# A change to a kernel

A Trainium2 kernel in raw Bass. Each change is traced through the code before it is run; then its result is given, and at the end why.

## The inputs

From the reference program:

~~~python
kernel_name = 'mk_macaron_d1_jaxref_r8_a9ba8a'
_drawn_inputs = setup_inputs
def setup_inputs(seed: int=0):
    np.random.seed(seed)
    _w = jnp.asarray
    def _L0_attn_setup():
        import jax, jax.numpy as jnp
        import numpy as np
        NUM_HEADS = 16
        key = jax.random.key(seed)
        x = jax.random.normal(key, (4, 256, 128), dtype=jnp.float32)
        return {'x': x}
    _L0_attn_in = _L0_attn_setup()
    def _L0_ffn_setup():
        import jax, jax.numpy as jnp
        import numpy as np
        D_MODEL = 128
        NUM_EXPERTS = 8
        TOP_K = 2
        B, S = (4, 256)
        key = jax.random.key(seed)
        ks = jax.random.split(key, 7)
        scale_in = 1.0 / np.sqrt(D_MODEL)
        scale_hid = 1.0 / np.sqrt(2 * D_MODEL)
        return {'x': jax.random.normal(ks[0], (B, S, D_MODEL), dtype=jnp.float32), 'Wg': jax.random.normal(ks[1], (D_MODEL, NUM_EXPERTS), dtype=jnp.float32) * scale_in, 'bg': jnp.zeros((NUM_EXPERTS,), dtype=jnp.float32), 'W1': jax.random.normal(ks[2], (NUM_EXPERTS, D_MODEL, 2 * D_MODEL), dtype=jnp.float32) * scale_in, 'b1': jnp.zeros((NUM_EXPERTS, 2 * D_MODEL), dtype=jnp.float32), 'W2': jax.random.normal(ks[3], (NUM_EXPERTS, 2 * D_MODEL, D_MODEL), dtype=jnp.float32) * scale_hid, 'b2': jnp.zeros((NUM_EXPERTS, D_MODEL), dtype=jnp.float32)}
    _L0_ffn_in = _L0_ffn_setup()
    _d = {'L0_attn_x': _L0_attn_in['x'], 'L0_ffn_Wg': _L0_ffn_in['Wg'], 'L0_ffn_bg': _L0_ffn_in['bg'], 'L0_ffn_W1': _L0_ffn_in['W1'], 'L0_ffn_b1': _L0_ffn_in['b1'], 'L0_ffn_W2': _L0_ffn_in['W2'], 'L0_ffn_b2': _L0_ffn_in['b2']}
    _x0 = _d['L0_attn_x']
    _d['L0_attn_x'] = jax.random.normal(jax.random.fold_in(jax.random.key(seed), 1), (16, 512, 128), dtype=_x0.dtype)
    del _x0
    return _d
def setup_inputs(seed=0):
    import zlib
    import numpy as np
    out = dict(_drawn_inputs(seed))
    spreads = {'L0_ffn_bg': (0.0, 0.1), 'L0_ffn_b1': (0.0, 0.1), 'L0_ffn_b2': (0.0, 0.1)}
    factors = {}
    for name, (base, spread) in spreads.items():
        noise = np.random.default_rng([zlib.crc32(name.encode()), seed]).standard_normal(out[name].shape)
        drawn = base * np.exp(spread * noise) if base else spread * noise
        out[name] = jnp.asarray(drawn.astype(out[name].dtype))
    for name, factor in factors.items():
        out[name] = (out[name] * factor).astype(out[name].dtype)
    return out
~~~

## The kernel

This version passes the check below. Parts that the changes do not touch are left out, as marked.

~~~python
from contextlib import ExitStack
import concourse.bass as bass
import numpy as np
from concourse import mybir
P = 128
S, T, D = 16, 512, 128
J = T // P
E, F = 8, 256
C = F // P
TOPK = 2
AHEAD = 2
SMALL = 4
# ... lines 13 to 16 left out
G = H // Q
W = P // Q
UNITS = J * 2
RING = 6
SIDES = 2
EPS = 1e-5
CENTRED = float(T)
SCORE = 1.0 / CENTRED ** 2
UNIT = 4096.0
SHIFT = 50.0
NJOB = 8
WHOLE = S - NJOB
JOBS = 2 * WHOLE
SORTED = 2 * NJOB
TILES = 2 * NJOB + E - 1
REGION = NJOB * T + T
ROWS = E * REGION
SLOTS = NJOB * TOPK * J
XNS = 4
LOW = -3.0e38
# ... lines 37 to 47 stand in the diff
F32, F16, I32 = mybir.dt.float32, mybir.dt.float16, mybir.dt.int32
F32R = mybir.dt.float32r
ALU = mybir.AluOpType
ACT = mybir.ActivationFunctionType
AX = mybir.AxisListType
IDENT, TRI = 0, P
MINUS_HALF, EPSILON = TRI + E * E, TRI + E * E + 1
BELOW = TRI + E * E + 2
IDENT16 = BELOW + P // 2
BACKWARD = IDENT16 + P // 2
UPTO = BACKWARD + E
START = UPTO + E * E
STEPS = START + E
INDEX = STEPS + NJOB
INDEXED = INDEX + TILES
NCONST = INDEXED + TILES
def constants():
    c = np.zeros((P, NCONST), np.float32)
# ... lines 66 to 72 left out
    c[:, UPTO:UPTO + E * E] = (np.arange(E)[None, :] <= np.arange(E)[:, None]).reshape(-1)
    c[:, START:START + E] = REGION * np.arange(E)
    c[:, STEPS:STEPS + NJOB] = T * np.arange(NJOB)
    c[:, INDEX:INDEX + TILES] = np.arange(TILES)
    c[:, INDEXED:INDEXED + TILES] = T * np.arange(TILES)
    return c
def reached(eng, sem, value):
    if not isinstance(value, int) or value > 0:
        eng.wait_ge(sem, value)
def seq_of(n):
    return n if n < WHOLE else n - WHOLE + NJOB
def sorted_seq(q):
    return WHOLE + q if q < NJOB else q - NJOB
def side(n):
    return (n + WHOLE) % 2
def uses(n):
    return len([k for k in range(n + 1) if side(k) == side(n)])
# ... lines 90 to 96 stand in the diff
    return {early_base(q): q for q in range(EARLY)}.get(n)
def rows_slot(q):
    return q % XNS if q >= 2 else q + 2
def before_in_slot(q):
    return max([k for k in range(q) if rows_slot(k) == rows_slot(q)], default=None)
def third(m):
    return m % 3 if m < WHOLE * E else (m - WHOLE * E) % 3
def build(nc, x_in, wg_in, bg_in, w1_rows, b1_in, w2_rows, b2_in, const_in, gates_dram, sorted_rows, tile_rows, out):
    with ExitStack() as ctx:
        def sb(name, shape, dt=F32):
            return ctx.enter_context(nc.sbuf_tensor(name, shape, dt))
        def sem(name):
            return ctx.enter_context(nc.semaphore(name))
        def sems(name, n):
            return [sem(f"{name}_{k}") for k in range(n)]
        X = sb("X", [P, S * J * D])
        weights = sb("weights", [P, E, 4, F], F32R)
# ... lines 114 to 151 left out
        after = sb("after", [P, J])
# ... lines 153 to 194 left out
        equal, before, tied, ranks = [pairs[k // 2][:, k % 2 * J * E * E:(k % 2 + 1) * J * E * E].rearrange(
            "p (j e f) -> p j e f", j=J, e=E) for k in range(4)]
# ... lines 197 to 215 left out
        ps = ctx.enter_context(nc.psum_tensor("ps", [P, 8, T], F32))
# ... lines 217 to 219 left out
        def score_pair(n):
            return (n - PAUSE * UNITS) % 3 if n < PAUSE * UNITS else (n - PAUSE * UNITS + 1) % 3
        def score_banks(n):
            return slice(2 * score_pair(n), 2 * score_pair(n) + 2)
        def ring_at(n):
            return n % RING if n < PAUSE * UNITS else (n - PAUSE * UNITS) % RING
        def tile_pair(y, k):
            return (score_pair((S * G if y else PAUSE) * UNITS - 3) + k) % 3
# ... lines 228 to 243 left out
 f_mean f_rstd f_xn f_turned f_xnT f_xh f_xl f_logits f_logit_rows f_logits_turned f_lg f_before
# ... lines 245 to 254 left out
 a_turned a_operands a_scores a_probs a_mixed a_copied a_back a_recip a_normed a_added""".split()
        sm = {n: sem(n) for n in names}
# ... lines 257 to 282 left out
        def _(sp):
# ... lines 284 to 340 left out
            def second_stream(i):
                if i == TILES + 11:
                    store_gates(WHOLE)
                    sp.wait_ge(sm["a_turned"], S * G)
# ... lines 345 to 394 left out
            sp.wait_ge(sm["stored"], 16 * S)
# ... lines 396 to 421 left out
        def ffn_turn(pe, n):
            pe.wait_ge(sm["f_xn"], n + 1)
# ... lines 424 to 426 left out
            if n == WHOLE:
                pe.wait_ge(sm["a_normed"], S * G // SIDES)
# ... lines 429 to 454 left out
        def ffn_turn_gates(pe, n):
            pe.wait_ge(sm["f_gate"], n + 1)
            pe.wait_ge(sm["f_lg"], n + 1)
            if n < WHOLE and early_at(n - 2) is not None:
                pe.wait_ge(sm["r_lg"], early_at(n - 2) + 1)
            if n < WHOLE and early_at(n - 3) is not None:
# ... lines 461 to 466 left out
        def ffn_back(pe, n):
# ... lines 468 to 470 left out
            if early_at(n) is not None:
# ... lines 472 to 475 left out
        def ffn_hidden(pe, m):
            n, e, u = m // E, m % E, side(m // E)
            if m < E:
                pe.wait_ge(sm["w1_low"], m // PAIR + 1)
            if e == 0:
                pe.wait_ge(sm["f_xh"], n + 1)
                pe.wait_ge(sm["f_xl"], n + 1)
            for c in range(C):
                at = slice(c * P, (c + 1) * P)
                o = ps[:, hidden_bank(m, c), :]
                if m in (WHOLE * E, WHOLE * E + 1):
                    pe.wait_ge(sm["t_low"], (2 * TILES - 2 + m % 2) * C + c + 1)
                else:
                    reached(pe, sm["f_low"], (m - 2) * C + c + 1)
                nc.tensor.matmul(o, weights[:, e, 0, at], xh[:, u, :], start=True, stop=False)
                nc.tensor.matmul(o, weights[:, e, 0, at], xl[:, u, :], start=False, stop=False)
                nc.tensor.matmul(o, weights[:, e, 1, at], xh[:, u, :], start=False, stop=True).then_inc(sm["f_hidden"], 1)
# ... lines 493 to 510 left out
        def early_tensor(pe, n, e):
            if e == 7 and early_at(n) is not None:
                pe.wait_ge(sm["f_xl"], n + 3)
                route_turn(pe, early_at(n))
            if e == 0 and early_at(n - 1) is not None:
                pe.wait_ge(sm["f_lg"], n + 2)
                route_logits(pe, early_at(n - 1))
            if e == 1 and early_at(n - 2) is not None:
# ... lines 519 to 522 left out
        def early_vector(dve, n, e):
            if e == 2 and early_at(n) is not None:
                route_stats(dve, early_at(n))
            if e == 5 and early_at(n) is not None:
                route_rows(dve, early_at(n))
            if early_at(n - 1) is not None:
                if e in (2, 4, 5):
                    route_rank(dve, early_at(n - 1), [(2, 4, 5).index(e)])
            if early_at(n - 2) is not None:
# ... lines 532 to 535 left out
        def early_scalar(act, n, e):
            if e == 7 and early_at(n) is not None:
                q = early_at(n)
                act.wait_ge(sm["r_turned"], q + 1)
                act.wait_ge(sm["f_logits"], n + 3)
                nc.scalar.activation(xnT[:, :], ps[:, PREP, :], ACT.Copy).then_inc(sm["r_xnT"], 1)
            if e == 0 and early_at(n - 1) is not None:
                q = early_at(n - 1)
                act.wait_ge(sm["r_logits"], q + 1)
                reached(act, sm["r_taken"], q)
                nc.scalar.activation(rlg[:, :, :], logits_ps, ACT.Copy).then_inc(sm["r_lg"], 1)
            if e == 1 and early_at(n - 2) is not None:
                route_second(act, early_at(n - 2))
        def early_gpsimd(pool, n, e):
            if e == 3 and early_at(n) is not None:
                norm_pool(pool, "r_", early_at(n), early_at(n) % 2)
            if n < WHOLE - 1 and early_at(n - 2) is not None and e >= 4:
                send(pool, early_at(n - 2), e - 4)
            if n < WHOLE and early_at(n - 3) is not None and e < 4:
                send(pool, early_at(n - 3), e + 4)
        def ffn_tensor(pe, first, last):
# ... lines 557 to 567 stand in the diff
            else:
                ffn_turn(pe, first + 1)
                ffn_logits(pe, first + 1)
                ffn_turn_logits(pe, first + 1)
            for n in range(first, last):
                for e in range(E):
                    m = n * E + e
                    if m + 2 < last * E:
                        ffn_hidden(pe, m + 2)
                    if m == 1:
                        ffn_logits(pe, 1)
                    ffn_expert(pe, m)
                    if m == 0:
                        ffn_turn(pe, 1)
                    if m == 1:
                        ffn_turn_logits(pe, 1)
                    if e == 2 and n > first:
                        ffn_back(pe, n - 1)
# ... lines 586 to 598 left out
                    if n == WHOLE - 1:
                        if e == 5:
                            pe.wait_ge(sm["a_cent"], 1)
                            pe.wait_ge(sm["r_pos"], EARLY)
# ... lines 603 to 614 left out
        def first_half_of_w1(act, q):
            act.wait_ge(sm["w1_shifted"], q + 1)
            if q == 0:
                act.wait_ge(sm["b1_in"], 16)
            nc.scalar.activation(pair(weights, q)[:, :, 0, :], pair(W1s, q), ACT.Copy).then_inc(sm["w1_high"], 1)
        def second_half_of_w1(dve, q):
            dve.wait_ge(sm["w1_high"], q + 1)
            nc.vector.tensor_tensor(pair(weights, q)[:, :, 1, :], pair(W1s, q), pair(weights, q)[:, :, 0, :].bitcast(F32),
                                    ALU.subtract).then_inc(sm["w1_low"], 1)
# ... lines 624 to 633 left out
        def ffn_low_rows(dve, n):
            dve.wait_ge(sm["f_xh"], n + 1)
            nc.vector.tensor_tensor(xl[:, side(n), :], ps[:, rows_bank(n), :], xh[:, side(n), :].bitcast(F32), ALU.subtract).then_inc(sm["f_xl"], 1)
# ... lines 637 to 662 left out
        def ffn_stats(dve, n):
            if n < WHOLE:
                dve.wait_ge(x_loaded(seq_of(n)), 16)
            else:
                dve.wait_ge(sm["a_added"], (seq_of(n) + 1) * G // SIDES)
            norm_stats(dve, "f_", seq_of(n), n, side(n))
        def ffn_norm_rows(dve, n):
            if n in (WHOLE, WHOLE + 1):
                q = max(k for k in range(SORTED) if rows_slot(k) == side(n))
                dve.wait_ge(sent[q % XNS], 16 * TOPK * J * (q // XNS + 1))
            norm_rows(dve, "f_", seq_of(n), n, side(n), lambda rows, u, j: (xnf[:, u, j, 0:D - 1], rows[:, 0:D - 1]),
                      [("f_turned", before_on_side(n) + 1)] + ([("f_again", 1)] if n == WHOLE + 2 else []))
# ... lines 675 to 677 left out
        def ffn_vector(dve, first, last):
            def halve(m):
                reached(dve, sm["f_expert"], m - 2)
                for c in range(C):
                    dve.wait_ge(sm["f_high"], m * C + c + 1)
                    nc.vector.scalar_tensor_tensor(low[:, third(m), c, :], ps[:, hidden_bank(m, c), :], 0.0,
                                                   high[:, third(m), c, :].bitcast(F32), ALU.max, ALU.subtract).then_inc(sm["f_low"], 1)
            def scale(m):
                n, e = m // E, m % E
                u = side(n)
                if e == 0:
                    if n == 0:
                        dve.wait_ge(sm["b2_set"], 1)
                    if n == WHOLE:
                        dve.wait_ge(sm["t_back"], 2 * TILES)
                    dve.wait_ge(gates_ahead[u], 16 * uses(n))
                    reached(dve, sm["f_back"], before_on_side(n) + 1)
                    into = acc[:, u, :]
                else:
                    if n == WHOLE and e == 1:
                        tiles_stored(dve, 2 * TILES)
                    reached(dve, sm["f_summed"], n * (E - 1) + (e - 2 if e > 2 else 0))
                    into = part[:, e % 2, :]
                if e == AHEAD:
                    dve.wait_ge(gates_rest[u], 16 * (E // AHEAD - 1) * uses(n))
                dve.wait_ge(sm["f_expert"], m + 1)
                nc.vector.scalar_tensor_tensor(into, ps[:, output_bank(m), :], b2T[:, e:e + 1], gates_on_all[u][:, e, :],
# ... lines 705 to 727 stand in the diff
                halve(first * E + 1)
                ffn_ranking(dve, first + 1)
            for n in range(first, last):
                for e in range(E):
                    m = n * E + e
                    if m > first * E and m != 1:
                        scale(m - 1)
                    if m + 2 < last * E:
# ... lines 736 to 741 stand in the diff
                    if e == (3 if n == 0 else 1) and n < last - 1:
                        ffn_gating(dve, n + 1)
                    if e == 3 and n > first:
                        ffn_add(dve, n - 1)
                    if n < last - 2:
                        if e == 0:
                            ffn_stats(dve, n + 2)
                        if e == 3:
                            ffn_norm_rows(dve, n + 2)
                        if e == 6:
                            ffn_low_rows(dve, n + 2)
                        if e == 7:
                            ffn_ranking(dve, n + 2)
                    if n == WHOLE - 2:
                        if e == 0:
                            norm_stats(dve, "a_", 0, 0, 0)
                        if e == 3:
# ... lines 759 to 761 left out
                    if n == WHOLE - 1:
# ... lines 763 to 772 left out
                        if e == 7:
                            route_stats(dve, EARLY)
                    if n < WHOLE:
                        early_vector(dve, n, e)
                    if (n - WHOLE, e) in ADDED:
                        at = ADDED[n - WHOLE, e]
                        combine_half(dve, NJOB + at // TOPK, at % TOPK)
# ... lines 780 to 785 left out
        def ffn_copy_rows(act, n):
            act.wait_ge(sm["f_turned"], n + 1)
            reached(act, sm["f_logits"], n)
            if early_at(n - 3) is not None:
# ... lines 790 to 793 left out
        def ffn_copy_high(act, n):
            if n == WHOLE:
                act.wait_ge(sm["f_again"], 1)
                act.wait_ge(sm["t_hidden"], (2 * TILES - 1) * C)
            elif n == WHOLE + 1:
                act.wait_ge(sm["t_hidden"], 2 * TILES * C)
            else:
                reached(act, sm["f_hidden"], (before_on_side(n) + 1) * E * C)
            nc.scalar.activation(xh[:, side(n), :], ps[:, rows_bank(n), :], ACT.Copy).then_inc(sm["f_xh"], 1)
# ... lines 803 to 812 left out
        def ffn_weights(act, n):
            act.wait_ge(sm["f_below"], n + 1)
            reached(act, sm["f_picked"], n)
            nc.scalar.activation(weight[:, :, :], below[:, :, :], ACT.Exp).then_inc(sm["f_weight"], 1)
        def ffn_copy_gates(act, n):
            act.wait_ge(sm["f_gturned"], n + 1)
            reached(act, sm["f_gates_stored"], 16 * n)
            if n == WHOLE:
                act.wait_ge(sm["a_scores"], S * G * UNITS)
            nc.scalar.activation(gate_rows[:, side(n), :], ps[0:E, TURN, :], ACT.Copy).then_inc(sm["f_gate_rows"], 1)
        def ffn_scalar(act, first, last):
            def relu(m):
                if m in (WHOLE * E, WHOLE * E + 1):
                    act.wait_ge(sm["t_expert"], 2 * TILES - 1 + m % 2)
                reached(act, sm["f_expert"], m - 2)
                for c in range(C):
                    act.wait_ge(sm["f_hidden"], m * C + c + 1)
# ... lines 830 to 837 stand in the diff
                first_half_of_w2(act, 0)
                act.wait_ge(sm["b2_turned"], 1)
                nc.scalar.activation(b2T[:, :], ps[:, output_bank(0), 0:E], ACT.Copy).then_inc(sm["b2_set"], 1)
                relu(0)
                ffn_weights(act, 0)
                first_half_of_w1(act, 2)
# ... lines 844 to 850 stand in the diff
                relu(first * E)
                relu(first * E + 1)
                ffn_copy_rows(act, first + 1)
                ffn_copy_high(act, first + 1)
                ffn_copy_logits(act, first + 1)
                ffn_copy_turned(act, first + 1)
            for n in range(first, last):
                for e in range(E):
                    m = n * E + e
                    if m + 2 < last * E:
                        relu(m + 2)
# ... lines 862 to 867 stand in the diff
                    if e == (AHEAD + 2 if n == 0 else AHEAD + 1) and n < last - 1:
                        ffn_copy_gates(act, n + 1)
                    if n < last - 2:
                        if e == 4:
                            ffn_copy_rows(act, n + 2)
                        if e == 5:
                            ffn_copy_high(act, n + 2)
                            ffn_copy_logits(act, n + 2)
                        if e == 6:
                            ffn_copy_turned(act, n + 2)
                    if e == (2 if n == 0 else 0) and n < last - 1:
                        ffn_weights(act, n + 1)
                    if n < WHOLE:
                        early_scalar(act, n, e)
        def ffn_ties(pool, n):
            pool.wait_ge(sm["f_equal"], n + 1)
            tri = K[:, TRI:TRI + E * E].unsqueeze(1).to_broadcast([P, J, E * E])
            nc.gpsimd.tensor_tensor(tied[:, :, :, :].rearrange("p j e f -> p j (e f)"),
                                    equal[:, :, :, :].rearrange("p j e f -> p j (e f)"), tri, ALU.mult).then_inc(sm["f_tied"], 1)
            pool.wait_ge(sm["f_before"], n + 1)
            pool.wait_ge(sm["f_tied"], n + 1)
            reached(pool, sm["f_rank"], n)
            nc.gpsimd.tensor_tensor(ranks[:, :, :, :], before[:, :, :, :], tied[:, :, :, :], ALU.add).then_inc(sm["f_ranks"], 1)
        def ffn_gpsimd(pool, first, last):
            def total_up(m):
                n, e = m // E, m % E
                pool.wait_ge(sm["f_scaled"], m + 1)
                reached(pool, sm["f_summed"], n * (E - 1) + e - 1)
                nc.gpsimd.tensor_tensor(acc[:, side(n), :], acc[:, side(n), :], part[:, e % 2, :], ALU.add).then_inc(sm["f_summed"], 1)
            if first == 0:
                norm_pool(pool, "f_", 0, side(0))
# ... lines 899 to 904 stand in the diff
            for n in range(first, last):
                for e in range(E):
                    m = n * E + e
                    if e >= 2 or (e == 0 and n > first):
                        total_up(m - 1)
                    if n >= WHOLE:
                        c = (n - WHOLE) * RATE + e + (e > 1)
                        for at in (range(c, c + 2) if e == 1 else range(c, c + 1)):
                            if at < NJOB * TOPK * J:
                                collect(pool, NJOB + at // (TOPK * J), at % (TOPK * J))
                    if n < WHOLE:
                        early_gpsimd(pool, n, e)
                    if n < last - 2 and e == 1:
                        norm_pool(pool, "f_", n + 2, side(n + 2))
                    if n < last - 2 and e == 7:
                        ffn_ties(pool, n + 2)
                    if n == WHOLE - 2 and e == 1:
# ... lines 922 to 936 left out
        def route_rows(dve, q):
            other = before_in_slot(q)
            if other is not None:
                dve.wait_ge(sent[other % XNS], 16 * TOPK * J * (other // XNS + 1))
            norm_rows(dve, "r_", sorted_seq(q), q, q % 2, lambda rows, u, j: (xn[:, rows_slot(q), j, 0:D - 1], rows[:, 0:D - 1]),
                      [("f_turned", WHOLE)] if q >= EARLY else [])
        def route_turn(pe, q):
            pe.wait_ge(sm["r_xn"], q + 1)
            for j in range(J):
                ins = nc.tensor.transpose(ps[:, PREP if q < EARLY else MISC, j * P:(j + 1) * P], xn[:, rows_slot(q), j, :], ident)
# ... lines 947 to 970 left out
        def tensor_stream(pe, a, b, at_slot):
            def turn(t):
                pe.wait_ge(tile_in[t % 3], 16 * (t // 3 + 1))
                if t == a:
                    pe.wait_ge(sm["a_probs"], (PAUSE if a == 0 else S * G) * UNITS - 2)
# ... lines 976 to 980 left out
            def hidden(t):
# ... lines 982 to 985 left out
                for c in range(C):
                    at = slice(c * P, (c + 1) * P)
                    o = ps[:, tile_bank(t, c), :]
                    if t in (a, a + 1):
                        pe.wait_ge(sm["a_probs"], (PAUSE if a == 0 else S * G) * UNITS - 1 + t - a)
# ... lines 991 to 1150 left out
        def combine_half(dve, q, k):
            s, u = sorted_seq(q), q % 2
            if k == 0:
                dve.wait_ge(gathered[u], 16 * TOPK * J * (q // 2 + 1))
                dve.wait_ge(sm["r_gates"], q + 1)
                dve.wait_ge(sm["r_gate_one"], q + 1)
            else:
                dve.wait_ge(sm["c_half"], q + 1)
            for j in range(J):
                ins = nc.vector.scalar_tensor_tensor(tokens(s, j, 1), found[:, u, k, j, :], gates[:, q, k, j:j + 1], tokens(s, j, 1),
                                                     ALU.mult, ALU.add)
            ins.then_inc(sm["c_half"] if k == 0 else sm["c_added"], 1)
        def vector_stream(dve, a, b, before_slot):
# ... lines 1164 to 1167 left out
            def halve(t):
                reached(dve, sm["t_expert"], t - 1)
                for c in range(C):
                    dve.wait_ge(sm["t_high"], t * C + c + 1)
                    nc.vector.scalar_tensor_tensor(low[:, t % 2, c, :], ps[:, tile_bank(t, c), :], 0.0,
                                                   high[:, t % 2, c, :].bitcast(F32), ALU.max, ALU.subtract).then_inc(sm["t_low"], 1)
            def copy_out(t):
                dve.wait_ge(sm["t_back"], t + 1)
                reached(dve, tile_stored[t % 2], 16 * (t // 2))
                if t in (0, TILES):
                    dve.wait_ge(sm["a_mixed"], PAUSE * J if t == 0 else S * G * J)
                nc.vector.tensor_copy(tile_out[:, t % 2, :], ps[:, TILE_BACK, :]).then_inc(sm["t_out"], 1)
            for i in stream(a, b):
# ... lines 1181 to 1185 left out
                if in_stream(i + 1, a, b):
                    halve(i + 1)
# ... lines 1188 to 1191 left out
        def scalar_stream(act, a, b, at_slot):
            of = {}
            def choose(t):
                if t % TILES == 0:
                    act.wait_ge(sm["g_expert"], t // TILES + 1)
                of[t] = nc.scalar.value_load(expert_of[0:1, t // TILES, t % TILES:t % TILES + 1], min_val=0, max_val=E - 1)
                reached(act, sm["t_expert"], t - 2)
                nc.scalar.activation(chosen[:, t % 3, :, :].rearrange("p k f -> p (k f)"),
                                     weights[:, bass.ds(of[t], 1), :, :].rearrange("p a k f -> p (a k f)"), ACT.Copy).then_inc(sm["t_weights"], 1)
            def x_high(t):
                act.wait_ge(sm["t_turned"], t + 1)
                reached(act, sm["t_hidden"], (t - 1) * C)
                nc.scalar.activation(xh[:, t % 2, :], ps[:, tile_turn(t), :], ACT.Copy).then_inc(sm["t_xh"], 1)
            def relu(t):
                reached(act, sm["t_expert"], t - 1)
                for c in range(C):
                    act.wait_ge(sm["t_hidden"], t * C + c + 1)
                    nc.scalar.activation(high[:, t % 2, c, :], ps[:, tile_bank(t, c), :], ACT.Relu).then_inc(sm["t_high"], 1)
            def biased(t):
                act.wait_ge(sm["t_expert"], t + 1)
                reached(act, sm["t_back"], t - 1)
                if t in (0, TILES):
                    act.wait_ge(sm["a_mixed"], PAUSE * J if t == 0 else S * G * J)
# ... lines 1215 to 1226 stand in the diff
                    relu(i + 1)
                if i == a - 1:
                    choose(a + 2)
                if i > a and in_stream(i + 2, a, b):
                    choose(i + 2)
                if in_stream(i, a, b):
                    biased(i)
                at_slot(i)
        def send(pool, q, n):
            if n == 0:
                pool.wait_ge(sm["r_slot"], q + 1)
                if q % NJOB == NJOB - 1:
                    pool.wait_ge(tail_cleared[q // NJOB], 16 * E)
            k, j = n // J, n % J
            nc.gpsimd.indirect_dma_start(sorted_rows[q // NJOB], bass.IndirectOffsetOnAxis(ap=slot[:, q % XNS, k, j:j + 1], axis=0),
                                         xn[:, rows_slot(q), j, :], None).then_inc(sent[q % XNS], 16)
        def collect(pool, q, n):
            if n == 0:
                pool.wait_ge(sm["g_home"], q // NJOB + 1)
                if q % NJOB == 0:
                    tiles_stored(pool, (q // NJOB + 1) * TILES)
                    pool.wait_ge(sm["t_turned"], (q // NJOB + 1) * TILES)
                reached(pool, sm["c_added"], q - 1)
            k, j = n // J, n % J
            nc.gpsimd.indirect_dma_start(found[:, q % 2, k, j, :], None, tile_rows[q // NJOB],
                                         bass.IndirectOffsetOnAxis(ap=home[:, q, k, j:j + 1], axis=0)).then_inc(gathered[q % 2], 16)
# ... lines 1253 to 1255 left out
        def attn_turn(pe, g):
            s, hg = g // G, g % G
            if hg == 0:
                pe.wait_ge(sm["a_rows"], s + 1)
            for k in range(2):
                for j in range(J):
                    rows = rows16[:, k, j * H + hg * Q:j * H + (hg + 1) * Q, :].rearrange("p h w -> p (h w)")
# ... lines 1263 to 1269 left out
        def attn_scores(pe, n):
            g, j, half = n // UNITS, n % UNITS // 2, n % 2
            if n % UNITS == 0:
# ... lines 1273 to 1275 left out
            if n == PAUSE * UNITS:
                pe.wait_ge(sm["t_low"], TILES * C)
            if n == PAUSE * UNITS + 2:
                pe.wait_ge(sm["t_y"], TILES)
                pe.wait_ge(sm["t_xl"], TILES)
            reached(pe, sm["a_probs"], n - 2)
            for odd in range(2):
                q = 2 * half + odd
# ... lines 1284 to 1287 left out
        def attn_mix(pe, g, j):
            s, hg = g // G, g % G
            sd, m = hg % SIDES, hg // SIDES
            if hg == 0 and j == 0:
                pe.wait_ge(sm["a_value"], s + 1)
            if g == PAUSE and j == 0:
                pe.wait_ge(sm["t_out"], TILES)
            if sd == 0 and j == 0:
                reached(pe, sm["a_copied"], g // SIDES)
            pe.wait_ge(sm["a_probs"], g * UNITS + 2 * j + 2)
            for q in range(Q):
                ins = nc.tensor.matmul(ps[q * W:(q + 1) * W, MIX, :], value[:, s % 2, sd, j, m, q, :],
                                       ring[ring_at(g * UNITS + 2 * j + q // 2)][:, q % 2, :],
                                       start=(sd == 0 and j == 0), stop=(sd == SIDES - 1 and j == J - 1))
            ins.then_inc(sm["a_mixed"], 1)
        def attn_last_back(pe, b):
            if b < S * G:
                pe.wait_ge(sm["a_operands"], b + 1)
            else:
                pe.wait_ge(sm["g_count"], 2)
            attn_back(pe, b // SIDES - 1)
        def attn_tensor(pe, a, b):
            for g in range(a, b):
                s, hg = g // G, g % G
# ... lines 1312 to 1320 stand in the diff
                    if k == (4 if g == 0 else 0) and g + 1 < S * G:
                        if g == 0:
                            pe.wait_ge(sm["f_added"], WHOLE)
                        reached(pe, sm["a_normed"], (g - 1) // SIDES)
                        if hg == 0 and earlier is not None:
                            pe.wait_ge(sm["r_pos"], earlier + 1)
                        if hg == 1 and job is not None:
                            pe.wait_ge(sm["r_xnT"], job + 1)
                        if hg == 2 and job is not None:
                            pe.wait_ge(sm["r_lg"], job + 1)
                        elif hg == 2 and s + 1 < S:
                            pe.wait_ge(sm["a_cent"], s + 2)
                        attn_turn(pe, g + 1)
                    if k == 2 and hg == 0 and s in LAST:
                        pe.wait_ge(sm["a_operands"], g + 2)
                        group_base(pe, LAST.index(s))
                    if k == 2 and hg == 0 and s in RUSH:
                        pe.wait_ge(sm["a_operands"], g + 2)
                        group_total(pe, RUSH.index(s))
                    if k == 4 and g % SIDES == 0 and g > a:
                        if g + 1 < S * G:
                            pe.wait_ge(sm["a_operands"], g + 2)
                        if hg == 0 and s in LAST:
                            pe.wait_ge(sm["g_zrowf"], LAST.index(s) + 1)
                        if hg == 0 and s in RUSH:
                            pe.wait_ge(sm["g_count"], RUSH.index(s) + 1)
                        attn_back(pe, g // SIDES - 1)
                    if k == 4 and hg == 1 and s + 1 < S:
                        pe.wait_ge(sm["a_operands"], g + 2)
                        attn_means(pe, s + 1)
                    if k == 6 and hg == 0 and job is not None:
# ... lines 1352 to 1354 left out
                    if k == 6 and hg == 1 and job is not None:
                        pe.wait_ge(sm["a_cent"], s + 2)
                        route_logits(pe, job)
                    if k == 6 and hg == 3 and job is not None:
# ... lines 1359 to 1394 left out
        def attn_operands(dve, g):
# ... lines 1396 to 1398 left out
            reached(dve, sm["a_scores"], (g - 1) * UNITS)
# ... lines 1400 to 1404 left out
        def attn_finish(dve, m):
            s, half = m * SIDES // G, m % (G // SIDES)
# ... lines 1407 to 1420 left out
            for sd in range(SIDES):
                at = (half * SIDES + sd) * Q * HD
# ... lines 1423 to 1425 left out
        def attn_vector(dve, a, b):
            for g in range(a, b):
                s, hg = g // G, g % G
                job, earlier = job_at(s), job_at(s - 1)
                more = s + 1 < S
                if hg == 0 and earlier is not None:
                    route_slots(dve, earlier)
                if hg == 1 and job is not None:
                    route_copy_rows(dve, job)
                if hg == 2 and job is not None:
                    route_copy_logits(dve, job)
                if g == 0:
                    norm_stats(dve, "a_", 1, 1, 1)
                    ffn_add(dve, WHOLE - 1)
                if g % SIDES == 0 and g > a:
                    attn_copy(dve, g // SIDES - 1)
                if g + 1 < S * G:
                    attn_operands(dve, g + 1)
                if hg == 0 and s in LAST:
                    group_tails(dve, LAST.index(s))
# ... lines 1446 to 1454 stand in the diff
                        norm_stats(dve, "a_", s + 1, s + 1, (s + 1) % 2)
                if hg == 0 and job is not None:
                    route_rows(dve, job)
                if hg == 1 and more:
                    attn_norm_rows(dve, s + 1)
                    attn_sum(dve, s + 1)
                if hg == 2 and more:
                    attn_high_rows(dve, s + 1)
                    attn_low_rows(dve, s + 1)
                if g % SIDES == 0 and g > a:
                    attn_finish(dve, g // SIDES - 1)
                if hg == 1 and more:
                    attn_centre(dve, s + 1)
                if hg == 2 and more:
                    attn_shift(dve, s + 1)
                if hg == 0 and s in RUSH:
# ... lines 1471 to 1481 stand in the diff
            for n in range(a * UNITS, b * UNITS):
                s = n // (G * UNITS)
                act.wait_ge(sm["a_scores"], n + 1)
                if n == RING - 2:
                    act.wait_ge(sm["f_back"], WHOLE)
                if n == PAUSE * UNITS + 4:
                    act.wait_ge(sm["t_back"], TILES)
                if n == PAUSE * UNITS + 5:
                    tiles_stored(act, TILES)
                reached(act, sm["a_mixed"], max((n - RING) // 2 + 1, PAUSE * J if n >= PAUSE * UNITS else 0))
                nc.scalar.activation(ring[ring_at(n)], ps[:, score_banks(n), :], ACT.Exp, scale=SCORE).then_inc(sm["a_probs"], 1)
                if n % (G * UNITS) == 2 and job_at(s - 1) is not None:
                    route_second(act, job_at(s - 1))
        def attn_clear_rows(pool):
            pool.wait_ge(sm["f_scaled"], WHOLE * E - E)
            nc.gpsimd.memset(rows16[:, :, :, 3 * HD:], 0.0).then_inc(sm["a_cleared"], 1)
            pool.wait_ge(sm["a_cleared"], 1)
# ... lines 1499 to 1512 left out
                    rows.rearrange("p a (q i) -> p a q i", i=HD))
            ins.then_inc(sm["a_value"], 1)
        def attn_gpsimd(pool, s, half):
            earlier = job_at(s - 1)
            if s == 0:
                earlier = early_at(WHOLE - 3)
            more = s + 1 < S
            q = s + 2 - WHOLE
            first = s * G * UNITS
            for i in range(8 * half, 8 * half + 8):
                if s == 0 and i == 0:
                    norm_pool(pool, "r_", EARLY, EARLY % 2)
                if i == 2 and more:
                    norm_pool(pool, "a_", s + 1, (s + 1) % 2)
                if i == 7 and more:
                    attn_square_rows(pool, s + 1)
                if i == 9 and more:
# ... lines 1530 to 1552 stand in the diff
        def _(pool):
            nc.gpsimd.memset(WG[:, :], 0.0).then_inc(sm["set_up"], 1)
            nc.gpsimd.memset(xn[:, :, :, D - 1:D], 1.0).then_inc(sm["set_up"], 1)
            nc.gpsimd.memset(ones[:, :], 1.0)
            nc.gpsimd.memset(ones16[:, :], 1.0)
            nc.gpsimd.memset(zeros[:, :], 0.0).then_inc(sm["set_up"], 1)
            nc.gpsimd.memset(value[:, :, :, :, :, :, :], 0.0).then_inc(sm["value_set"], 1)
            pool.wait_ge(sm["value_set"], 1)
            for sd in range(SIDES):
                at = sd * (HD + 1) + HD
                nc.gpsimd.memset(value[:, :, sd, :, :, :, at:at + 1], 1.0).then_inc(sm["value_set"], 1)
            pool.wait_ge(sm["value_set"], 1 + SIDES)
            pool.wait_ge(sm["const_in"], 16)
            ffn_gpsimd(pool, 0, WHOLE)
            for half in range(2 * S):
                attn_gpsimd(pool, half // 2, half % 2)
            norm_pool(pool, "f_", WHOLE, side(WHOLE))
            norm_pool(pool, "f_", WHOLE + 1, side(WHOLE + 1))
# ... lines 1571 to 1573 left out
        def _(pe):
            def first_stream(i):
                if i == -2:
                    attn_mix(pe, PAUSE - 1, J - 1)
                if i == -1:
                    attn_last_back(pe, PAUSE)
                if i == TILES - 1:
                    attn_scores(pe, PAUSE * UNITS)
                    attn_scores(pe, PAUSE * UNITS + 1)
            def second_stream(i):
                if i == TILES - 2:
                    attn_mix(pe, S * G - 1, J - 1)
                if i == TILES - 1:
                    attn_last_back(pe, S * G)
# ... lines 1588 to 1597 left out
                if i == 2 * TILES - 1:
                    ffn_hidden(pe, WHOLE * E)
                    ffn_hidden(pe, WHOLE * E + 1)
            pe.wait_ge(sm["const_in"], 16)
            ffn_tensor(pe, 0, WHOLE)
            attn_tensor(pe, 0, PAUSE)
            tensor_stream(pe, 0, TILES, first_stream)
            attn_tensor(pe, PAUSE, S * G)
# ... lines 1606 to 1609 left out
        def _(act):
            def nothing(i):
                pass
            def second_stream(i):
# ... lines 1614 to 1623 left out
                if i == 2 * TILES - 2:
                    ffn_copy_high(act, WHOLE)
# ... lines 1626 to 1632 left out
            attn_scalar(act, 0, PAUSE)
            scalar_stream(act, 0, TILES, nothing)
            attn_scalar(act, PAUSE, S * G)
# ... lines 1636 to 1638 left out
        def _(dve):
            def first_stream(i):
                if i == -1:
                    attn_copy(dve, PAUSE // SIDES - 1)
                if i == 0:
                    attn_finish(dve, PAUSE // SIDES - 1)
# ... lines 1645 to 1648 left out
            def second_stream(i):
                if i == TILES - 1:
                    attn_copy(dve, S * G // SIDES - 1)
                if i == TILES:
                    attn_finish(dve, S * G // SIDES - 1)
                if i == TILES + 1:
                    ffn_stats(dve, WHOLE)
                if i == TILES + 2:
                    ffn_stats(dve, WHOLE + 1)
                if i == TILES + 4:
                    ffn_norm_rows(dve, WHOLE)
                if i == TILES + 5:
                    ffn_norm_rows(dve, WHOLE + 1)
# ... lines 1662 to 1667 left out
                if i == 2 * TILES - 1:
                    ffn_low_rows(dve, WHOLE)
# ... lines 1670 to 1672 left out
            attn_vector(dve, 0, PAUSE)
            vector_stream(dve, 0, TILES, first_stream)
            attn_vector(dve, PAUSE, S * G)
# ... lines 1676 to 1678 left out
def kernel(**inputs):
# ... lines 1680 to 1686 left out
    out = nc.dram_tensor("out", (S, T, D), F32, kind="ExternalOutput").ap()
# ... lines 1688 to 1692 left out
~~~

## The check

Each version is built for the chip and then run in the instruction-level simulator with its race detector on. The run must end, and the outputs must be finite and agree with the reference within bounds. A version can fail by a data race, a semaphore race, a deadlock, NaN or inf, wrong values, a read of memory that it has not written, or a refusal by the build. The simulator fills memory that was never written with NaN and refuses most reads of bytes that still belong to an earlier tile.

## Change 1, to the kernel above

~~~diff
--- before.py
+++ after.py
@@ -37,11 +37,10 @@
 EARLY = 3
 LAST = NJOB - EARLY - 1, 2 * NJOB - 2
 RUSH = NJOB - EARLY, 2 * NJOB - 1
-MIDDLE = WHOLE - 2
-PAUSE = 4 * MIDDLE + 2
+TILED = WHOLE - 2
+PAUSE = 4 * TILED
 PACE = 2, 4, 7, 8, 10, 12, 13, 16, 17, 20, 22, 24, 26, 27, 30, 32
 LAST_SENDS = 2, 4, 6, 8, 10, 12, 14, 16
-FIRST_COLLECTS = 16, 17, 19, 20, 22, 23, 25, 26
 RATE = E + 1
 ADDED = {(1, 2): 0, (1, 4): 1, (2, 2): 2, (2, 4): 3, (3, 0): 4, (3, 2): 5, (3, 5): 6, (4, 0): 7, (4, 4): 8, (4, 5): 9,
          (5, 4): 10, (5, 5): 11, (6, 4): 12, (6, 5): 13, (7, 2): 14, (7, 4): 15}
@@ -90,7 +89,7 @@
 def before_on_side(n):
     return max([k for k in range(n) if side(k) == side(n)], default=-1)
 def job_at(s):
-    return s + EARLY if 0 <= s < RUSH[0] else s + 1 if MIDDLE < s < RUSH[1] else None
+    return s + EARLY if 0 <= s < RUSH[0] else s + 1 if TILED < s < RUSH[1] else None
 def early_base(q):
     return 1 + 2 * q
 def early_at(n):
@@ -557,11 +556,10 @@
             if first == 0:
                 ffn_turn(pe, 0)
                 ffn_logits(pe, 0)
+                ffn_hidden(pe, 0)
                 ffn_turn_logits(pe, 0)
                 pe.wait_ge(sm["small_in"], 16 * SMALL)
                 nc.tensor.transpose(ps[:, output_bank(0), 0:E], b2[:, :], ident[0:E, 0:E]).then_inc(sm["b2_turned"], 1)
-            if first == 0:
-                ffn_hidden(pe, 0)
                 ffn_hidden(pe, 1)
                 pe.wait_ge(sm["b2_set"], 1)
                 ffn_turn_gates(pe, 0)
@@ -705,23 +703,22 @@
                                                ALU.add, ALU.mult).then_inc(sm["f_scaled"], 1)
             if first == 0:
                 ffn_stats(dve, 0)
+                ffn_norm_rows(dve, 0)
                 shift_w1(dve, 0)
-                ffn_norm_rows(dve, 0)
+                second_half_of_w1(dve, 0)
+                ffn_low_rows(dve, 0)
                 shift_wg(dve)
-                second_half_of_w1(dve, 0)
                 shift_w1(dve, 1)
-                ffn_low_rows(dve, 0)
                 ffn_ranking(dve, 0)
                 second_half_of_w1(dve, 1)
                 shift_w1(dve, 2)
                 ffn_gating(dve, 0)
+                ffn_stats(dve, 1)
                 halve(0)
+                ffn_norm_rows(dve, 1)
+                halve(1)
                 shift_w1(dve, 3)
-                ffn_stats(dve, 1)
-                halve(1)
                 second_half_of_w1(dve, 2)
-                ffn_norm_rows(dve, 1)
-                second_half_of_w1(dve, 3)
             else:
                 halve(first * E)
                 ffn_low_rows(dve, first + 1)
@@ -736,6 +733,7 @@
                         halve(m + 2)
                     if m == 0:
                         ffn_low_rows(dve, 1)
+                        second_half_of_w1(dve, 3)
                     if m == 1:
                         scale(0)
                         ffn_ranking(dve, 1)
@@ -830,8 +828,8 @@
                     nc.scalar.activation(high[:, third(m), c, :], ps[:, hidden_bank(m, c), :], ACT.Relu).then_inc(sm["f_high"], 1)
             if first == 0:
                 first_half_of_w1(act, 0)
+                ffn_copy_high(act, 0)
                 ffn_copy_rows(act, 0)
-                ffn_copy_high(act, 0)
                 first_half_of_w1(act, 1)
                 ffn_copy_logits(act, 0)
                 ffn_copy_turned(act, 0)
@@ -844,7 +842,6 @@
                 relu(1)
                 first_half_of_w2(act, 1)
                 ffn_copy_gates(act, 0)
-                first_half_of_w1(act, 3)
                 first_half_of_w2(act, 2)
                 first_half_of_w2(act, 3)
             else:
@@ -862,6 +859,7 @@
                     if m == 0:
                         ffn_copy_rows(act, 1)
                         ffn_copy_high(act, 1)
+                        first_half_of_w1(act, 3)
                     if m == 1:
                         ffn_copy_logits(act, 1)
                         ffn_copy_turned(act, 1)
@@ -899,6 +897,7 @@
                 ffn_ties(pool, 0)
                 second_half_of_w2(pool, 0)
                 norm_pool(pool, "f_", 1, side(1))
+                pool.wait_ge(sm["f_xn"], 2)
                 for q in range(1, CHUNKS):
                     second_half_of_w2(pool, q)
             ffn_ties(pool, first + 1)
@@ -1215,12 +1214,9 @@
                 nc.scalar.activation(tile_y[:, t % 2, :], ps[:, tile_output(t), :], ACT.Identity,
                                      bias=b2T[:, bass.ds(of[t], 1)]).then_inc(sm["t_y"], 1)
             for i in stream(a, b):
-                if i == a - 2 and a == 0:
-                    choose(a)
-                    choose(a + 1)
                 if in_stream(i + 2, a, b):
                     x_high(i + 2)
-                if i == a - 2 and a > 0:
+                if i == a - 2:
                     choose(a)
                     choose(a + 1)
                 if in_stream(i + 1, a, b):
@@ -1312,9 +1308,11 @@
                 job, earlier = job_at(s), job_at(s - 1)
                 for k in range(UNITS):
                     n = g * UNITS + k
+                    if n == 0:
+                        attn_mix(pe, 0, 0)
                     if n + 2 < b * UNITS:
                         attn_scores(pe, n + 2)
-                    if k % 2 == 0 and n >= a * UNITS + 2:
+                    if k % 2 == 0 and n >= max(a * UNITS + 2, 4):
                         attn_mix(pe, (n - 2) // UNITS, (n - 2) % UNITS // 2)
                     if n == 2:
                         ffn_back(pe, WHOLE - 1)
@@ -1446,9 +1444,6 @@
                 if hg == 0 and s in RUSH:
                     group_counts(dve, RUSH.index(s))
                 if hg == 0 and more:
-                    if s + 1 == WHOLE:
-                        combine_half(dve, 0, 0)
-                        combine_half(dve, 0, 1)
                     if WHOLE <= s + 1:
                         dve.wait_ge(sm["c_added"], s + 2 - WHOLE)
                     if s > 0:
@@ -1471,11 +1466,11 @@
                     group_tiles(dve, RUSH.index(s))
                 if hg == 1 and earlier is not None:
                     route_gates(dve, earlier)
-                if hg == (2 if s == MIDDLE else 1) and job_at(s + 1) is not None:
+                if hg == 1 and job_at(s + 1) is not None:
                     route_stats(dve, job_at(s + 1))
                 if hg == 3 and job is not None:
                     route_rank(dve, job)
-                if hg == 3 and WHOLE < s + 2 < S:
+                if hg == 3 and WHOLE <= s + 2 < S:
                     combine_half(dve, s + 2 - WHOLE, 0)
                     combine_half(dve, s + 2 - WHOLE, 1)
         def attn_scalar(act, a, b):
@@ -1530,23 +1525,20 @@
                     attn_values(pool, s + 1)
                 if i == 14 and job_at(s + 1) is not None:
                     norm_pool(pool, "r_", job_at(s + 1), job_at(s + 1) % 2)
-                if s == RUSH[1]:
+                if s in RUSH:
                     if half == 0:
                         pool.wait_ge(sm["a_probs"], first + LAST_SENDS[i])
                         send(pool, earlier, i)
                 elif earlier is not None and i % 2 == 0:
                     pool.wait_ge(sm["a_probs"], first + PACE[i])
                     send(pool, earlier, i // 2)
-                if q == 0 and half == 1:
-                    pool.wait_ge(sm["a_probs"], first + FIRST_COLLECTS[i - 8])
-                    collect(pool, 0, i - 8)
-                if q == 1 and i in (0, 1, 2, 3, 5, 7, 9, 11):
+                if q == 0 and i in (0, 1, 2, 3, 5, 7, 9, 11):
                     pool.wait_ge(sm["a_probs"], first + PACE[i])
-                    collect(pool, 1, i if i < 4 else i // 2 + 2)
-                if 1 < q < NJOB and i % 2 == 1 and i < 12:
+                    collect(pool, 0, i if i < 4 else i // 2 + 2)
+                if 0 < q < NJOB and i % 2 == 1 and i < 12:
                     pool.wait_ge(sm["a_probs"], first + PACE[i])
                     collect(pool, q, i // 2 + 2)
-                if 0 < q < NJOB - 1 and i in (13, 15):
+                if 0 <= q < NJOB - 1 and i in (13, 15):
                     pool.wait_ge(sm["a_probs"], first + PACE[i])
                     collect(pool, q + 1, i // 2 - 6)
         @block.gpsimd
~~~

### Trace

1. The hunks, in order.
 - Constants: `PAUSE` goes from 4·6+2 = 26 to 4·6 = 24, `FIRST_COLLECTS` goes, and `MIDDLE` becomes `TILED` (still 6).
 - `job_at`: rename only.
 - `ffn_tensor`: `ffn_hidden(pe, 0)` moves ahead of `ffn_turn_logits(pe, 0)`.
 - `ffn_vector` prologue: norm, shift, halving and low-row steps are reordered, and `second_half_of_w1(dve, 3)` moves to m == 0.
 - `ffn_scalar`: `ffn_copy_high(act, 0)` and `ffn_copy_rows(act, 0)` swap, and `first_half_of_w1(act, 3)` moves to m == 0.
 - `ffn_gpsimd`: a wait on `f_xn` ≥ 2 is added.
 - `scalar_stream`: `choose(0)` and `choose(1)` come after `x_high(0)`.
 - `attn_tensor`: `attn_mix(pe, 0, 0)` moves from n = 2 to n = 0.
 - `attn_vector`: `combine_half` for q = 0 and `route_stats` are rescheduled.
 - `attn_gpsimd`: sends at s = 5 and collects at s = 6 are rescheduled.

2. Constants. The factor 4 together with hg in 0..3 fits G = 4; UNITS = 8. `PAUSE * UNITS` is 192 instead of 208. `score_pair(191)` = 191 % 3 = 2 and `score_pair(192)` = 1; `ring_at(192)` = 0 where 191 gave 5. `tile_pair(0, k)` starts from `score_pair(189)` = 0. These helpers all follow `PAUSE`. 24 is even, so `PAUSE // SIDES - 1` = 11 names a whole pair of groups.

3. PE prologue. Can `ffn_hidden(pe, 0)` in its earlier place block a producer it needs? It waits `w1_low` ≥ 1, `f_xh` ≥ 1 and `f_xl` ≥ 1. DVE now issues `second_half_of_w1(dve, 0)` and `ffn_low_rows(dve, 0)` before `ffn_ranking(dve, 0)`, so neither sits behind the logits turn. ACT supplies `w1_high` and `f_xh` with its first two calls. No cycle in the printed waits.

4. DVE prologue. `second_half_of_w1(dve, 2)` waits `w1_high` ≥ 3, raised by `first_half_of_w1(act, 2)` after `ffn_weights(act, 0)`; `w1_shifted` reaches 3 before `ffn_gating(dve, 0)`. `halve(0)` and `halve(1)` need `relu(0)` and `relu(1)`, which need hidden 0 and 1. The pair q = 3 covers experts 6 and 7, if `PAIR` is 2, and is first needed by `ffn_hidden(pe, 6)`, issued at m = 4. It is produced at m = 0 on ACT and DVE. That ordering closes through `pe.wait_ge(sm["w1_low"], m // PAIR + 1)`.

5. ACT prologue, the swap. The new queue begins `first_half_of_w1(act, 0)`, `ffn_copy_high(act, 0)`, `ffn_copy_rows(act, 0)`. `ffn_copy_high` reads `ps[:, rows_bank(n), :]`, which holds the transposed rows. Which wait orders that read after the PE transposes?
 - For n = 0 it takes the else branch: `reached(act, sm["f_hidden"], (before_on_side(n) + 1) * E * C)`. `before_on_side(0)` is the default -1, so the value is 0, and `reached` emits no wait for 0.
 - The function has no `f_turned` wait. That wait stands in `ffn_copy_rows`: `act.wait_ge(sm["f_turned"], n + 1)`. Formerly it came first on the same queue and covered both reads. Now it follows the read.

6. Can the preceding call imply the transposes are complete? `first_half_of_w1(act, 0)` waits `w1_shifted` ≥ 1 and `b1_in` ≥ 16. `w1_shifted` is raised by the DVE `shift_w1(dve, 0)`. Its body is left out, but in the passing version it stood before `ffn_norm_rows(dve, 0)`, while PE begins the turn only after `pe.wait_ge(sm["f_xn"], n + 1)`. Had `shift_w1(0)` waited for the turn, that passing version would have hung. It therefore carries no completion of PE's transposes.
 In the new order DVE issues `ffn_norm_rows` first, which permits PE to start transposing, and then the shift. That gives both sides a common predecessor, but no edge from transpose to ACT read.
 The Trainium skill's overview says engines run their own instruction streams in parallel and synchronise only through semaphores. PE's write and ACT's read are therefore unordered.

7. Does a later instruction repair it? `ffn_copy_rows(act, 0)` waits `f_turned` after the high copy is already issued. `ffn_low_rows(dve, 0)` waits `f_xh` ≥ 1, which comes from the unguarded copy itself. `ffn_hidden(pe, 0)` is likewise downstream. The lines before `ffn_scalar` in the ACT block are left out, but an `f_turned` ≥ 1 wait there would precede `first_half_of_w1`; no printed line supplies one.
 For n = 1 the order remains `ffn_copy_rows(act, 1)`, then `ffn_copy_high(act, 1)`, and for n = 2 rows at e == 4, high at e == 5. Only n = 0 loses the edge.

8. Which symptom would it give? PE is released by `f_xn`. ACT must additionally sit through the DVE shift and its own copy of a W1 pair, so the transposes likely finish first in simulated time. The bytes would then be written and finite, but the accesses stay unordered. If ACT came first, it would read a bank without those rows; the PSUM page also warns that a TensorE write and a ScalarE access on one bank and quadrant at once is a collision. With the race detector on, a conflict is the expected report if the transposes come first.

9. Remaining places. Pool waits `f_xn` ≥ 2 after `norm_pool(pool, "f_", 1, side(1))`; DVE reaches `ffn_norm_rows(dve, 1)` after `halve(0)`, which needs none of the later W2 chunks. That wait is reachable.
 `x_high(0)` ahead of `choose(0)` waits only `t_turned` in the first stream. `attn_mix(pe, 0, 0)` waits `a_probs` ≥ 2; whether scores 0 and 1 were issued earlier lies in left-out lines.
 At s = 6, q = 0, collects use n = 0..7 at i in (0, 1, 2, 3, 5, 7, 9, 11), and i = 13, 15 start q = 1 with n = 0, 1. At s = 7, i = 1..11 odd give n = 2..7. Each index appears once. `combine_half(dve, 0, ·)` at s = 6, hg = 3 precedes the `c_added` ≥ 1 wait at s = 7, hg = 0.

10. Weighing. Steps 2 to 4 and 9 show no fault in the printed lines. Step 5 shows a cross-engine PSUM read at the very start whose only ordering wait has moved behind it, on every schedule. The forecast is a data race between the PE transposes into `rows_bank(0)` and ACT's `ffn_copy_high(act, 0)`. A read of unwritten PSUM is the less likely first report.

Verdict before the run: it fails with a data race (chance of passing: 6 in 100).

### Result

The version failed with a data race.

~~~text
PsumBankConflict: PSUM bank conflict (core 0): Activation READ(ps) and the earlier PE WRITE(ps) both use PSUM bank 6, partitions 0-31, and nothing orders them: the earlier instruction is PE instruction #4 and engine Activation is only synchronized with PE instructions through #0.
Prior Instruction I-3020 :  PE Matmult out=[dt.float32@ps_set+3456:[[4096, 128], [1, 128]]] in=[dt.float32@K_set:[[456, 128], [1, 128]], dt.float32@xn_set+384:[[2048, 128], [1, 128]]] start_tensor_calc=True stop_tensor_calc=True is_transpose=True tile_size=(128, 128) tile_position=(0, 0)  update:S[f_turned]++1
Current Instruction I-11660 : ACT Activation out=[dt.float32r@xh_set:[[1024, 128], [1, 512]]] in=[dt.float32@ps_set+3072:[[4096, 128], [1, 512]], 0, 1, 0] func=ActivationFunctionType.Copy  update:S[f_xh]++1
~~~

## Trying a fix

Step 5 found this fault. PE instruction #4 is the last transpose into bank 6, raising `f_turned`; the Activation read raising `f_xh` is `ffn_copy_high(act, 0)`, synchronized with PE only through #0. The swap put it ahead of the wait in `ffn_copy_rows(act, 0)`. A bare wait would likely leave that later rows copy unordered with `ffn_low_rows(dve, 0)` on one bank.

~~~diff
--- before.py
+++ after.py
@@ -829,6 +829,6 @@
             if first == 0:
                 first_half_of_w1(act, 0)
+                ffn_copy_rows(act, 0)
                 ffn_copy_high(act, 0)
-                ffn_copy_rows(act, 0)
                 first_half_of_w1(act, 1)
                 ffn_copy_logits(act, 0)
~~~

With the two calls in their former order, the `f_turned` wait precedes both ACT reads of bank 6, and `f_xh` releases the DVE read only after both. No cycle appears: `f_turned` needs only the DVE norm, now issued first. The remaining risk is a fault hidden behind this one, chiefly the earlier `attn_mix(pe, 0, 0)` into the `MIX` bank, whose former users stand partly in left-out lines. A pass is more likely than not. Chance of passing: 76 in 100.

The patched version passed the check.

The run confirms that restoring rows before high clears the conflict and that the early `attn_mix(pe, 0, 0)` passes here; the patched version was not run on a chip. The patch cures the fault and gives up only the swapped pair. The reason for refusing a bare wait rests on the left-out body of `ffn_copy_rows` and was not run. "`f_turned` needs only the DVE norm" is false: PE first runs `pe.wait_ge(sm["const_in"], 16)`.

## Why change 1 failed

The rule is the message's bank-conflict check; the PSUM page of the Trainium skill states the same hazard per bank and 32-partition quadrant. Before the change, the `f_turned` wait came earlier on ACT's in-order queue and covered the high copy, whose own `reached` has the value 0 for n = 0 and emits nothing.

A chip has no such edge either: an overlap raises `PSUM_COLLISION` with wrong data, and an early read takes stale rows. Whether it would happen in a given run depends on timing (not run).

The trace in hindsight. The forecast was right, and by the true cause. Step 5 decided it. Step 6 argued through the left-out body of `shift_w1` and through its old place before `ffn_norm_rows(dve, 0)`; the message settles that doubt, and step 7's about unseen ACT lines, since it shows ACT without the edge. Step 8's timing of the transposes was a guess; the message calls the write the earlier access, which agrees with it, but gives no times. Steps 4 and 9 rested partly on left-out lines, `PAIR` and the early scores; the patched version keeps those edits and passes.

To carry over. When two calls on one engine's queue are swapped, list the waits inside each, with their values for the index at hand, and ask of each read which wait covers the write that it takes: a call that has no such wait, or whose wait reduces to zero, may have relied on the other call's wait.
